# A change to a kernel

A Trainium2 kernel in Tile for eight cores. Each change is traced through the code before it is run; then its result is given, and at the end why.

## The inputs

From the reference program:

~~~python
kernel_name = 'mk_decoder_preln_d1_seqx_r4_23ee3c'
~~~

The reference program's inputs, by name, type and shape, before any split over the cores:

~~~text
x: bfloat16 [4, 512, 512]
ctx_512: bfloat16 [4, 512, 128]
L0_attn_weight_qkv: bfloat16 [3072, 512]
L0_attn_weight_proj: bfloat16 [512, 2048]
L0_ffn_gate_w: bfloat16 [8, 512]
L0_ffn_w1: bfloat16 [8, 352, 512]
L0_ffn_w2: bfloat16 [8, 352, 512]
L0_ffn_w3: bfloat16 [8, 512, 352]
L0_ffn_sw1: bfloat16 [704, 512]
L0_ffn_sw2: bfloat16 [704, 512]
L0_ffn_sw3: bfloat16 [512, 704]
~~~

## The kernel

This version passes the check below.

~~~python
from contextlib import ExitStack
from itertools import chain, islice
import numpy as np
import concourse.bass as bass
from concourse import mybir
from concourse.libnrt import PhysicalAddress, get_dma_mask_from_physical, logical_to_physical_core_id
F32 = mybir.dt.float32
BF = mybir.dt.bfloat16
I32 = mybir.dt.int32
ALU = mybir.AluOpType
ACT = mybir.ActivationFunctionType
AX = mybir.AxisListType
POOL = mybir.EngineType.Pool
GROUPS = [list(range(8))]
EPS = 1e-5
SC = 1.0 / float(np.sqrt(128.0))
XSC = 0.25
MAGIC = 0x5F1FFFF9
SEED_C, SEED_D = 0.703952253, 2.38924456
NB = 11
NS = 6
REC_LO, REC_HI = float(np.exp(-60.0)), float(np.exp(40.0))
def input_shard_spec():
    b = ("core_a", "core_b")
    return {
        "x": (b, None, None),
        "ctx_512": (b, None, None),
        "L0_attn_weight_qkv": ("hbm", None),
        "L0_attn_weight_proj": (None, "hbm"),
        "L0_ffn_w1": ("hbm", None, None),
        "L0_ffn_w2": ("hbm", None, None),
        "L0_ffn_w3": ("hbm", None, None),
    }
def phys_of_rank(arm, r):
    first = arm.logical - arm.logical % 8
    return logical_to_physical_core_id(first + r, arm.node_id_4, trn_type="TRN2")
def engines_between(a, b):
    mask = get_dma_mask_from_physical(a, b)
    return [e for e in range(16) if mask >> e & 1]
def transfer(sem, dst_phys, engines, src, dst):
    pa = PhysicalAddress.from_phys(dst_phys)
    return bass.RemoteDMATransfer(
        dma_engine_mask=sum(1 << e for e in engines),
        srcs=[src],
        dsts=[bass.Dst(dst, rid=pa.rid, pnc=pa.pnc, write_sem=sem.sem)],
        alu_op=bass.HOSTGEN_ALU_COPY,
    )
def merge(*streams, until=None):
    live = [[start, k, gen, rate] for k, (gen, start, rate) in enumerate(streams)]
    while live:
        live.sort(key=lambda e: (e[0], e[1]))
        cost = next(live[0][2], None)
        if cost is None:
            if live.pop(0)[2] is until:
                return
        else:
            live[0][0] += cost * live[0][3]
def kernel(tc, ins, outs):
    nc = tc.nc
    x_d, ctx_d = ins["x"], ins["ctx_512"]
    wqkv_d, wp_d = ins["L0_attn_weight_qkv"], ins["L0_attn_weight_proj"]
    gate_d = ins["L0_ffn_gate_w"]
    w1_d, w2_d, w3_d = ins["L0_ffn_w1"], ins["L0_ffn_w2"], ins["L0_ffn_w3"]
    sw1_d, sw2_d, sw3_d = ins["L0_ffn_sw1"], ins["L0_ffn_sw2"], ins["L0_ffn_sw3"]
    out = outs[0]
    pid = nc.partition_id()
    half = pid % 2
    comb_own = [nc.dram_tensor("comb_own%d" % i, (8, 128), BF).ap() for i in range(2)]
    comb_peer = [nc.dram_tensor("comb_peer%d" % i, (8, 128), BF).ap() for i in range(2)]
    es = ExitStack()
    with es:
        big = es.enter_context(tc.tile_pool(name="big", bufs=1))
        wk = es.enter_context(tc.tile_pool(name="wk", bufs=3))
        sml = es.enter_context(tc.tile_pool(name="sml", bufs=2))
        ps = es.enter_context(tc.psum_pool(name="ps", bufs=1))
        def sc_tile():
            return ps.tile([128, 2, 512], F32, name="sc", tag="sc", bufs=2)
        def mm(shape, dt=F32):
            return ps.tile(shape, dt, name="mm", tag="mm", bufs=3)
        def acc_tile():
            return ps.tile([128, 512], F32, name="acc", tag="acc", bufs=1)
        flip = [0]
        def evict(o, i, eng=None):
            if eng is None:
                flip[0] ^= 1
                eng = "v" if flip[0] else "s"
            if eng == "v":
                nc.vector.tensor_copy(o, i)
            else:
                nc.scalar.copy(o, i)
        xb = big.tile([128, 4, 512], BF, name="xb")
        x_v = x_d[0, :, :].rearrange("(b p) c -> p b c", p=128)
        wqT = big.tile([128, 6144], BF, name="wqT", tag="wqT")[:].rearrange("p (k r) -> p k r", k=4)
        pT = big.tile([128, 8, 512], BF, name="pT", tag="pT")
        cn = big.tile([128, 4, 128], BF, name="cn")
        gn = big.tile([8, 512], BF, name="gn")
        w1T = big.tile([128, 4, NB * 128], BF, name="w1T")
        w2T = big.tile([128, 4, NB * 128], BF, name="w2T")
        s1T = big.tile([128, 4, NS * 128], BF, name="s1T")
        s2T = big.tile([128, 4, NS * 128], BF, name="s2T")
        w3n = big.tile([128, 4, 1408], BF, name="w3n")
        s3n = big.tile([128, 4, 768], BF, name="s3n")
        s3T = big.tile([128, NS, 512], BF, name="s3T")
        nc.sync.dma_start(out=xb[:, 0, :], in_=x_v[:, 0, :])
        nc.scalar.dma_start(out=xb[:, 1, :], in_=x_v[:, 1, :])
        nc.scalar.preload_act_table_set("natural_log_exp_and_others")
        for k in range(2):
            rows = slice(k * 768, (k + 1) * 768)
            nc.sync.dma_start_transpose(out=wqT[:, :, rows], in_=wqkv_d[rows, :])
        nc.sync.dma_start(out=xb[:, 2:4, :], in_=x_v[:, 2:4, :])
        nc.sync.dma_start_transpose(out=pT[:], in_=wp_d[:, :])
        for t, d in ((s1T, sw1_d), (s2T, sw2_d)):
            nc.gpsimd.memset(t[:, :, 704:768], 0.0)
            nc.sync.dma_start_transpose(out=t[:, :, 0:704], in_=d[:, :])
        for t, d in ((w1T, w1_d), (w2T, w2_d)):
            nc.sync.dma_start_transpose(out=t[:], in_=d[:, :, :].flatten_outer_dims())
        nc.sync.dma_start(out=cn[:], in_=ctx_d[0, :, :].rearrange("(b p) c -> p b c", p=128))
        nc.sync.dma_start(out=gn[:], in_=gate_d[:, :])
        ident = big.tile([128, 128], BF, name="ident")
        nc.gpsimd.memset(ident[:], 0.0)
        nc.gpsimd.affine_select(
            out=ident[:], in_=ident[:], compare_op=ALU.not_equal, fill=1.0,
            base=0, pattern=[[-1, 128]], channel_multiplier=1,
        )
        ones = big.tile([128, 128], BF, name="ones")
        nc.vector.memset(ones[:], 1.0)
        keep = big.tile([128, 128], BF, name="keep")
        nc.gpsimd.memset(keep[:], 1.0)
        nc.gpsimd.affine_select(
            out=keep[:], in_=keep[:], compare_op=ALU.is_ge, fill=0.0,
            base=0, pattern=[[1, 128]], channel_multiplier=-1,
        )
        maskq = big.tile([128, 128], BF, name="maskq")
        nc.gpsimd.memset(maskq[:], 0.0)
        nc.gpsimd.affine_select(
            out=maskq[:], in_=maskq[:], compare_op=ALU.is_ge, fill=-1e30,
            base=0, pattern=[[-1, 128]], channel_multiplier=1,
        )
        gmask = big.tile([128, 8], F32, name="gmask")
        nc.gpsimd.memset(gmask[:], 1.0)
        nc.gpsimd.affine_select(
            out=gmask[:], in_=gmask[:], compare_op=ALU.is_ge, fill=0.0,
            base=0, pattern=[[-16, 8]], channel_multiplier=1,
        )
        nc.gpsimd.affine_select(
            out=gmask[:], in_=gmask[:], compare_op=ALU.is_ge, fill=0.0,
            base=15, pattern=[[16, 8]], channel_multiplier=-1,
        )
        epst = big.tile([128, 1], F32, name="epst")
        nc.vector.memset(epst[:], EPS)
        def ln_stats(src, tag):
            st = sml.tile([128, 6], F32, name="sta" + tag)
            mv = sml.tile([128, 1, 2], F32, name="mva" + tag)
            nc.vector.bn_stats(st[:], src)
            nc.vector.bn_aggr(mv[:, 0, :], st[:])
            return mv
        def ln_root_act(mv, tag):
            y = sml.tile([128, 1], F32, name="ya" + tag)
            nc.scalar.activation(y[:], mv[:, 0, 1:2], ACT.Ln, bias=epst[:])
            nc.scalar.activation(y[:], y[:], ACT.Exp, scale=-0.5)
            return y
        def ln_scale_act(src, tag):
            mv = ln_stats(src, tag)
            return mv, ln_root_act(mv, tag)
        def ln_scale(src, tag):
            st = sml.tile([128, 6], F32, name="st" + tag)
            mv = sml.tile([128, 1, 2], F32, name="mv" + tag)
            ve = sml.tile([128, 1], F32, name="ve" + tag)
            y = sml.tile([128, 1], F32, name="y" + tag)
            a = sml.tile([128, 1], F32, name="a" + tag)
            nv = sml.tile([128, 2], F32, name="nv" + tag)
            nc.vector.bn_stats(st[:], src)
            nc.vector.bn_aggr(mv[:, 0, :], st[:])
            v = nc.vector
            v.tensor_scalar(ve[:], mv[:, 0, 1:2], EPS, None, ALU.add)
            v.tensor_scalar(y[:].bitcast(I32), ve[:].bitcast(I32), 1, None, ALU.logical_shift_right)
            steps = ((-SEED_C, SEED_C * SEED_D), (-0.5, 1.5))
            for k, (c1, _) in enumerate(steps):
                v.tensor_scalar(nv[:, k:k + 1], mv[:, 0, 1:2], EPS, c1, ALU.add, ALU.mult)
            v.tensor_scalar(y[:].bitcast(I32), y[:].bitcast(I32), -1.0, float(MAGIC), ALU.mult, ALU.add)
            for k, (_, c0) in enumerate(steps):
                v.scalar_tensor_tensor(a[:], y[:], nv[:, k:k + 1], y[:], ALU.mult, ALU.mult)
                v.scalar_tensor_tensor(y[:], a[:], c0, y[:], ALU.add, ALU.mult)
            return mv, y
        def bad_flag(rec, n):
            ok = sml.tile([128, n], F32, name="ok%d" % n)
            cnt = sml.tile([128, 1], F32, name="cnt")
            cb16 = sml.tile([128, 1], BF, name="cb16")
            nc.vector.tensor_scalar(ok[:], rec, REC_LO, None, ALU.is_ge)
            nc.vector.scalar_tensor_tensor(ok[:], rec, REC_HI, ok[:], ALU.is_le, ALU.mult)
            nc.vector.tensor_reduce(cnt[:], ok[:], AX.X, ALU.min)
            nc.vector.tensor_copy(cb16[:], cnt[:])
            return cb16, n
        def misc(wide):
            return sc_tile()[:, 0, :] if wide else mm([128, 512])[:]
        def add_flag(cb16_n, wide=False):
            cb16, n = cb16_n
            fl = sml.tile([128, 1], I32, name="fl")
            count = misc(wide)[:, 0:1]
            nc.tensor.matmul(count, ones[:], cb16[:], start=True, stop=True)
            nc.vector.tensor_scalar(fl[:], count, 127.5, None, ALU.is_lt)
            tc.mark_branch_hint_location("redo%d" % n, "LikelyTaken")
            return fl, n
        def when_bad(fl_n):
            fl, n = fl_n
            flag = nc.values_load(fl[0:1, 0:1], min_val=0, max_val=1)
            return tc.If(flag, preferred_fallthrough_block=True, label="redo%d" % n)
        def row_softmax(s, n, scale):
            mx = wk.tile([128, 1], F32, name="mx", bufs=2)
            p = wk.tile([128, 512], BF, name="pr", bufs=1)
            nc.vector.reduce_max(mx[:], s, axis=AX.X)
            nc.vector.tensor_scalar(mx[:], mx[:], -scale, None, ALU.mult)
            nc.scalar.activation(p[:, 0:n], s, ACT.Exp, scale=scale, bias=mx[:])
            return p
        def to_keys(p, n):
            pt = mm([128, 4, 128], BF)
            o = wk.tile([128, 4, 128], BF, name="pts", bufs=1)
            for j in range(n):
                nc.tensor.transpose(pt[:, j, :], p[:, j * 128:(j + 1) * 128], ident[:])
            nc.vector.tensor_copy(o[:, 0:n, :], pt[:, 0:n, :])
            return o
        def transpose4(src, dst, eng, wide=False):
            t = misc(wide).bitcast(BF)[:, 0:512].rearrange("p (k t) -> p k t", k=4)
            for k in range(4):
                nc.tensor.transpose(t[:, k, :], src[:, k * 128:(k + 1) * 128], ident[:])
            evict(dst, t, eng)
        xn = [big.tile([128, 2, 512], BF, name="xn%d" % h, tag="xn") for h in range(2)]
        xnT = [big.tile([128, 4, 256], BF, name="xnT%d" % h) for h in range(2)]
        qT = [big.tile([128, 2, 8, 128], BF, name="qT%d" % h) for h in range(2)]
        kT = [big.tile([128, 2, 256], BF, name="kT%d" % h) for h in range(2)]
        va = [big.tile([128, 2, 2, 129], BF, name="va%d" % h) for h in range(2)]
        oT = [big.tile([128, 8, 128], BF, name="oT%d" % i, tag="oT%d" % (i % 2)) for i in range(4)]
        pb = [big.tile([128, 2, 512], BF, name="pb%d" % h) for h in range(2)]
        x2 = [big.tile([128, 512], F32, name="x2_%d" % h) for h in range(2)]
        x3 = [big.tile([128, 512], F32, name="x3_%d" % h) for h in range(2)]
        recv1 = [big.tile([128, 512], BF, name="recv1_%d" % h) for h in range(2)]
        rec = [big.tile([128, n], F32, name="rec%d" % n) for n in (16, 48, 32)]
        def norm1(h):
            stats = [ln_stats(xb[:, 2 * h + u, :], "1%d" % u) for u in range(2)]
            scales = [ln_root_act(mv, "1%d" % u) for u, mv in enumerate(stats)]
            for u in range(2):
                nc.vector.tensor_scalar(
                    xn[h][:, u, :], xb[:, 2 * h + u, :], stats[u][:, 0, 0:1], scales[u][:], ALU.subtract, ALU.mult
                )
        def norm1_T(h, eng, between=None):
            for u in range(2):
                if u and between:
                    between()
                transpose4(xn[h][:, u, :], xnT[h][:, :, u * 128:(u + 1) * 128], eng)
        wqTv = wqT.rearrange("p k (g r) -> p k g r", g=2)
        def qkv(h, engs):
            ne = [0]
            def ev(o, i):
                evict(o, i, engs[ne[0] % len(engs)])
                ne[0] += 1
            nc.gpsimd.memset(va[h][:, :, :, 128:129], 1.0)
            for g in range(2):
                t = mm([128, 2, 256])
                for k in range(4):
                    r0 = g * 768 + 512
                    nc.tensor.matmul(
                        t[:, 0, :], wqT[:, k, r0:r0 + 128], xnT[h][:, k, :], start=(k == 0), stop=(k == 3)
                    )
                ev(kT[h][:, g, :], t[:, 0, :])
                yield 0.53
                for a in range(2):
                    t = mm([128, 2, 256])
                    for u in range(2):
                        r0 = g * 768 + (2 * a + u) * 128
                        for k in range(4):
                            nc.tensor.matmul(
                                t[:, u, :], wqT[:, k, r0:r0 + 128], xnT[h][:, k, :], start=(k == 0), stop=(k == 3)
                            )
                    hd = g * 4 + 2 * a
                    ev(
                        qT[h][:, :, hd:hd + 2, :].rearrange("p b u t -> p u b t"),
                        t[:].rearrange("p u (b t) -> p u b t", b=2),
                    )
                    yield 1.05
            t = mm([128, 2, 2, 128])
            for u in range(2):
                for k in range(4):
                    nc.tensor.matmul(
                        t[:, u, :, :], xnT[h][:, k, u * 128:(u + 1) * 128], wqTv[:, k, :, 640:768],
                        start=(k == 0), stop=(k == 3),
                    )
            ev(va[h][:, :, :, 0:128], t[:])
            yield 1.05
        def attn_scores(i, g):
            p = wk.tile([128, 4, 4, 128], BF, name="p", bufs=3)
            for j0 in range(0, i + 1, 2):
                n = min(2, i + 1 - j0)
                s = sc_tile()
                for u in range(n):
                    j = j0 + u
                    nc.tensor.matmul(
                        s[:, u, :], kT[j // 2][:, g, (j % 2) * 128:(j % 2 + 1) * 128],
                        qT[i // 2][:, i % 2, 4 * g:4 * g + 4, :].rearrange("p r t -> p (r t)"),
                        start=True, stop=True,
                    )
                nc.scalar.activation(
                    p[:, j0:j0 + n, :, :].rearrange("p j r t -> p j (r t)"), s[:, 0:n, :], ACT.Exp, scale=SC
                )
            nc.vector.tensor_tensor(
                p[:, i, :, :], p[:, i, :, :], keep[:].unsqueeze(1).to_broadcast([128, 4, 128]), ALU.mult
            )
            return p
        def rec1_of(i):
            return rec[i // 2][:, (i % 2) * 8:(i % 2 + 1) * 8]
        def attn_values(i, g, p):
            on = wk.tile([128, 4, 128], BF, name="on")
            rc = rec1_of(i)
            for a in range(2):
                o = mm([128, 2, 129])
                for u in range(2):
                    for j in range(i + 1):
                        nc.tensor.matmul(
                            o[:, u, :], p[:, j, 2 * a + u, :], va[j // 2][:, j % 2, g, :],
                            start=(j == 0), stop=(j == i),
                        )
                hd = 4 * g + 2 * a
                nc.vector.reciprocal(rc[:, hd:hd + 2].unsqueeze(2), o[:, :, 128:129])
                nc.vector.tensor_tensor(
                    on[:, 2 * a:2 * a + 2, :], o[:, :, 0:128],
                    rc[:, hd:hd + 2].unsqueeze(2).to_broadcast([128, 2, 128]), ALU.mult,
                )
            return on
        def attn_out(i, g, on, eng=None):
            transpose4(on[:].rearrange("p r d -> p (r d)"), oT[i][:, 4 * g:4 * g + 4, :], eng)
        def proj(i):
            t = mm([128, 512])
            for hd in range(8):
                nc.tensor.matmul(t[:], oT[i][:, hd, :], pT[:, hd, :], start=(hd == 0), stop=(hd == 7))
            slot = half if i % 2 == 0 else 1 - half
            nc.vector.tensor_copy(pb[i // 2][:, bass.ds(slot, 1), :].rearrange("p s c -> p (s c)"), t[:])
        def attention_units(h, values_done=None):
            todo = [(2 * h + u, g) for u in range(2) for g in range(2)]
            s_q, v_q = [], []
            for n in range(len(todo) + 2):
                if n < len(todo):
                    i, g = todo[n]
                    s_q.append((i, g, attn_scores(i, g)))
                    yield 0.26 * (i + 1)
                if 1 <= n <= len(todo):
                    i, g, p = s_q[n - 1]
                    v_q.append((i, g, attn_values(i, g, p)))
                    if n == len(todo) and values_done:
                        values_done()
                    yield 0.27 * (i + 1)
                if n >= 2:
                    i, g, on = v_q[n - 2]
                    attn_out(i, g, on, "v")
                    yield 0.26
                    if g == 1:
                        proj(i)
                        yield 2.1
        def safe_attention(h):
            with tc.For_i(0, 2) as g, tc.For_i(0, 4) as r:
                hd, gg = bass.ds(g * 4 + r, 1), bass.ds(g, 1)
                for u in range(2):
                    i = 2 * h + u
                    n = (i + 1) * 128
                    s = sc_tile()
                    for j in range(i + 1):
                        nc.tensor.matmul(
                            s[:, 0, j * 128:(j + 1) * 128], qT[h][:, u, hd, :].rearrange("p h t -> p (h t)"),
                            kT[j // 2][:, gg, (j % 2) * 128:(j % 2 + 1) * 128].rearrange("p g t -> p (g t)"),
                            start=True, stop=(j < i),
                        )
                    nc.tensor.matmul(s[:, 0, i * 128:n], ident[:], maskq[:], start=False, stop=True)
                    pt = to_keys(row_softmax(s[:, 0, 0:n], n, SC), i + 1)
                    o = mm([128, 129])
                    for j in range(i + 1):
                        nc.tensor.matmul(
                            o[:], pt[:, j, :], va[j // 2][:, j % 2, gg, :].rearrange("p g d -> p (g d)"),
                            start=(j == 0), stop=(j == i),
                        )
                    r_ = wk.tile([128, 1], F32, name="r1", bufs=2)
                    on = wk.tile([128, 128], BF, name="on1", bufs=2)
                    nc.vector.reciprocal(r_[:], o[:, 128:129])
                    nc.vector.tensor_scalar(on[:], o[:, 0:128], r_[:], None, ALU.mult)
                    t = mm([128, 128], BF)
                    nc.tensor.transpose(t[:], on[:], ident[:])
                    nc.vector.tensor_copy(oT[i][:, hd, :].rearrange("p h t -> p (h t)"), t[:])
            for u in range(2):
                proj(2 * h + u)
        ctxT = big.tile([128, 512], BF, name="ctxT")
        vx = big.tile([128, 4, 8, 17], BF, name="vx")
        q2 = [big.tile([128, 4, 128], BF, name="q2_%d" % h) for h in range(2)]
        q2z = [big.tile([128, 8, 512], BF, name="q2z%d" % h, tag="q2z%d" % h) for h in range(2)]
        def context():
            t = mm([128, 512], BF)
            for tb in range(4):
                nc.tensor.transpose(t[:, tb * 128:(tb + 1) * 128], cn[:, tb, :], ident[:])
            evict(ctxT[:], t[:], "s")
            nc.gpsimd.memset(vx[:, :, :, 16:17], 1.0)
            nc.gpsimd.tensor_copy(vx[:, :, :, 0:16], cn[:].rearrange("p t (g d) -> p t g d", g=8))
        def add_own(h):
            nc.vector.tensor_tensor(
                x2[h][:], xb[:, bass.ds(2 * h + half, 1), :].rearrange("p s c -> p (s c)"), pb[h][:, 0, :], ALU.add
            )
        def norm2_rows(h):
            nc.vector.tensor_tensor(x2[h][:], x2[h][:], recv1[h][:], ALU.add)
            mv, y = ln_scale_act(x2[h][:], "2") if h == 0 else ln_scale(x2[h][:], "2")
            xn2 = wk.tile([128, 512], BF, name="xn2", bufs=1)
            nc.vector.tensor_scalar(
                xn2[:].rearrange("p (r g d) -> p g r d", r=4, g=8),
                x2[h][:].rearrange("p (g r d) -> p g r d", g=8, r=4),
                mv[:, 0, 0:1], y[:], ALU.subtract, ALU.mult,
            )
            return xn2
        def norm2_T(h, xn2):
            transpose4(xn2[:], q2[h][:], "v")
            for g in range(8):
                (nc.gpsimd if g in (5, 6, 7) else nc.vector).tensor_scalar(
                    q2z[h][:, g, :], q2[h][:].rearrange("p r t -> p (r t)"), gmask[:, g:g + 1], None, ALU.mult
                )
        def rec2_of(h):
            return rec[1][:, 16:48] if h == 0 else rec[2][:]
        def cross_units(h):
            rc = rec2_of(h).rearrange("p (g r) -> p g r", g=8)
            prev = None
            o = None
            for n in range(9):
                ps_ = []
                if n < 8:
                    for j0 in range(0, 4, 2):
                        s = sc_tile()
                        for u in range(2):
                            j = j0 + u
                            nc.tensor.matmul(
                                s[:, u, :], ctxT[:, j * 128:(j + 1) * 128], q2z[h][:, n, :], start=True, stop=True
                            )
                        px = wk.tile([128, 2, 4, 128], BF, name="px", bufs=5)
                        nc.scalar.activation(px[:].rearrange("p j r t -> p j (r t)"), s[:], ACT.Exp, scale=XSC)
                        ps_.append(px)
                        yield 0.52
                if prev is not None:
                    g = n - 1
                    if g % 4 == 0:
                        o = acc_tile()[:, 0:272].rearrange("p (g r d) -> p g r d", g=4, r=4) if h == 1 and g == 0 \
                            else mm([128, 4, 4, 17])[:]
                    for r in range(4):
                        for j in range(4):
                            nc.tensor.matmul(
                                o[:, g % 4, r, :], prev[j // 2][:, j % 2, r, :], vx[:, j, g, :],
                                start=(j == 0), stop=(j == 3),
                            )
                    if g % 4 == 3:
                        add_cross(h, g // 4, o, rc[:, g - 3:g + 1, :])
                    yield 0.45
                prev = ps_
        def add_cross(h, gq, o, rc):
            tmp = wk.tile([128, 4, 4, 16], F32, name="tmp", bufs=2)
            nc.vector.reciprocal(rc.unsqueeze(3), o[:, :, :, 16:17])
            nc.vector.tensor_tensor(
                tmp[:], o[:, :, :, 0:16], rc.unsqueeze(3).to_broadcast([128, 4, 4, 16]), ALU.mult
            )
            cols = slice(gq * 256, (gq + 1) * 256)
            nc.vector.tensor_tensor(x3[h][:, cols], x2[h][:, cols], tmp[:].rearrange("p g r d -> p (g r d)"), ALU.add)
        def safe_cross(h):
            qv = q2z[h][:].rearrange("p g (r t) -> p (g r) t", r=4)
            with tc.For_i(0, 8) as g, tc.For_i(0, 4) as r:
                s = sc_tile()
                nc.tensor.matmul(
                    s[:, 0, :], qv[:, bass.ds(g * 4 + r, 1), :].rearrange("p g t -> p (g t)"), ctxT[:],
                    start=True, stop=True,
                )
                pt = to_keys(row_softmax(s[:, 0, :], 512, XSC), 4)
                o = mm([128, 17])
                for j in range(4):
                    nc.tensor.matmul(
                        o[:], pt[:, j, :], vx[:, j, bass.ds(g, 1), :].rearrange("p g d -> p (g d)"),
                        start=(j == 0), stop=(j == 3),
                    )
                rc = wk.tile([128, 1], F32, name="r2", bufs=2)
                cols = bass.ds(g * 64 + r * 16, 16)
                nc.vector.reciprocal(rc[:], o[:, 16:17])
                nc.vector.scalar_tensor_tensor(x3[h][:, cols], o[:, 0:16], rc[:], x2[h][:, cols], ALU.mult, ALU.add)
        xT = [big.tile([128, 2, 4, 128], BF, name="xT%d" % h) for h in range(2)]
        gT = big.tile([128, 4, 8], BF, name="gT")
        cT = [big.tile([128, 128], BF, name="cT%d" % h) for h in range(2)]
        cpd = big.tile([128, 128], BF, name="cpd")
        nc.gpsimd.memset(cpd[:], 0.0)
        tv = big.tile([128, 8], F32, name="tv")
        nc.gpsimd.memset(tv[:], 3e38)
        def gate():
            t = mm([128, 4, 8], BF)
            for k in range(4):
                nc.tensor.transpose(t[:, k, :], gn[:, k * 128:(k + 1) * 128], ident[0:8, 0:8])
            evict(gT[:], t[:], "s")
        def norm3_rows(h):
            mv, y = ln_scale(x3[h][:], "3")
            xn3 = wk.tile([128, 512], BF, name="xn3", bufs=1)
            nc.vector.tensor_scalar(xn3[:], x3[h][:], mv[:, 0, 0:1], y[:], ALU.subtract, ALU.mult)
            return xn3
        def norm3_T(h, xn3, wide=True):
            transpose4(xn3[:], xT[h][:, 0, :, :], "v", wide)
        def norm3(h):
            norm3_T(h, norm3_rows(h))
        def router(h, wide=False):
            router_logits(h, wide)
            router_T(h, wide)
        def router_logits(h, wide=False):
            ls = sml.tile([128, 8], F32, name="ls")
            m8 = sml.tile([128, 8], F32, name="m8")
            mr = sml.tile([128, 8], F32, name="mr")
            ex = sml.tile([128, 8], F32, name="ex")
            sm = sml.tile([128, 1], F32, name="sm")
            lg = misc(wide)[:, 0:8]
            for k in range(4):
                nc.tensor.matmul(lg, xT[h][:, 0, k, :], gT[:, k, :], start=(k == 0), stop=(k == 3))
            nc.vector.tensor_copy(ls[:], lg)
            nc.vector.max(m8[:], ls[:])
            nc.vector.tensor_copy(tv[:, 0:2], m8[:, 0:2])
            nc.vector.match_replace(mr[:], tv[:], ls[:], 3e38)
            nc.vector.tensor_scalar(ls[:], ls[:], m8[:, 0:1], None, ALU.subtract)
            nc.scalar.activation(ex[:], ls[:], ACT.Exp)
            nc.vector.reduce_sum(sm[:], ex[:], axis=AX.X)
            nc.vector.reciprocal(sm[:], sm[:])
            nc.vector.tensor_scalar(mr[:], mr[:], 3e38, None, ALU.is_ge)
            nc.vector.scalar_tensor_tensor(cpd[:, 0:8], ex[:], sm[:], mr[:], ALU.mult, ALU.mult)
        def router_T(h, wide=False):
            t = misc(wide).bitcast(BF)[:, 0:128]
            nc.tensor.transpose(t, cpd[:], ident[:])
            evict(cT[h][:], t, "v")
        cbx = [[big.tile([128, NB, 128], BF, name="cbx%d_%d" % (h, s)) for s in range(2)] for h in range(2)]
        def spread_weights(h, slot, src):
            dst = cbx[h][slot]
            for e in range(4):
                row = src[bass.ds(half * 4 + e, 1), :]
                lo, hi = 352 * e, 352 * (e + 1)
                while lo < hi:
                    b, p = divmod(lo, 128)
                    if p == 0 and hi - lo >= 128:
                        n = (hi - lo) // 128
                        nc.sync.dma_start(out=dst[:, b:b + n, :], in_=row.unsqueeze(1).to_broadcast([128, n, 128]))
                        lo += n * 128
                    else:
                        m = min(128 - p, hi - lo)
                        nc.sync.dma_start(out=dst[p:p + m, b, :], in_=row.to_broadcast([m, 128]))
                        lo += m
        def pair_send(stream, pieces):
            dsts = [d for d, _ in pieces]
            with tc.collective(replica_groups=GROUPS, shared_outs=dsts, sems=1, stream=stream) as cc:
                for arm in tc.SwitchCoreId([POOL], n=128):
                    phys = arm.pa.phys
                    engs = engines_between(phys, phys ^ 1)
                    cut = 2 if len(pieces) > 1 else 0
                    cc.remote_dma_fused([
                        transfer(cc.sems[0], phys ^ 1, engs[cut:] if k == 0 else engs[:cut], s, d)
                        for k, (d, s) in enumerate(pieces)
                    ])
                cc.wait_inc(cc.sems[0], 16, acquire=dsts)
        def transpose_out_weights(w3T):
            for src, dst, nblk in ((s3n, s3T, NS), (w3n, w3T, NB)):
                for b in range(nblk):
                    t = mm([128, 4, 128], BF)
                    for cb in range(4):
                        nc.tensor.transpose(t[:, cb, :], src[:, cb, b * 128:(b + 1) * 128], ident[:])
                    evict(dst[:, b, :], t[:].rearrange("p k c -> p (k c)"), "v")
                    yield 0.26
        def ffn_units(xs, parts, ups_done=None):
            late = []
            def down():
                hw, n, b, w3, acc, first, last = late.pop(0)
                for u in range(n):
                    nc.tensor.matmul(
                        acc, hw[:, u, :], w3[:, b + u, :], start=(first and u == 0), stop=(last and u == n - 1)
                    )
                return 0.26 * n
            for wa, wb, w3, nblk, cb, acc, first, last in parts:
                for b in range(0, nblk, 2):
                    n = min(2, nblk - b)
                    h = mm([128, 2, 2, 128])
                    for u in range(n):
                        for v, w in ((0, wa), (1, wb)):
                            for k in range(4):
                                nc.tensor.matmul(
                                    h[:, u, v, :], w[:, k, (b + u) * 128:(b + u + 1) * 128], xs[:, k, :],
                                    start=(k == 0), stop=(k == 3),
                                )
                    th = wk.tile([128, 4, 128], F32, name="th")
                    hT = wk.tile([128, 4, 128], BF, name="hT")
                    nc.scalar.activation(th[:, 0:n, :], h[:, 0:n, 0, :], ACT.Tanh, scale=0.5)
                    nc.vector.scalar_tensor_tensor(th[:, 0:n, :], th[:, 0:n, :], 1.0, h[:, 0:n, 0, :], ALU.add, ALU.mult)
                    nc.vector.scalar_tensor_tensor(hT[:, 0:n, :], th[:, 0:n, :], 0.5, h[:, 0:n, 1, :], ALU.mult, ALU.mult)
                    hw = hT
                    if cb is not None:
                        hw = wk.tile([128, 4, 128], BF, name="hw")
                        nc.gpsimd.tensor_tensor(hw[:, 0:n, :], hT[:, 0:n, :], cb[:, b:b + n, :], ALU.mult)
                    late.append((hw, n, b, w3, acc, first and b == 0, last and b + n == nblk))
                    if last and b + n == nblk and ups_done is not None:
                        ups_done.append(True)
                    yield 0.53 * n
                    if len(late) > 2:
                        yield down()
            while late:
                yield down()
        def ffn_quads(parts, done, left):
            late = []
            def down(hw, n, b, w3, accs, c, first, last):
                w = 512 // len(accs)
                for u in range(n):
                    nc.tensor.matmul(
                        accs[c], hw[:, u, :], w3[:, b + u, c * w:(c + 1) * w],
                        start=(first and u == 0), stop=(last and u == n - 1),
                    )
            def pop():
                k, args, accs, ends = late.pop(0)
                for c in range(len(accs)):
                    down(*args, accs, c, *ends)
                if k is not None:
                    done[k]()
            for k, (xs, (b0, b1), wa, wb, w3, _, cb, accs, first, last) in enumerate(parts):
                for b in range(b0, b1, 4):
                    n = min(4, b1 - b)
                    h = sc_tile()[:].rearrange("p a (u v t) -> p (a u) v t", u=2, v=2)
                    for u in range(n):
                        for v, w in ((0, wa), (1, wb)):
                            for kk in range(4):
                                nc.tensor.matmul(
                                    h[:, u, v, :], w[:, kk, (b + u) * 128:(b + u + 1) * 128], xs[:, kk, :],
                                    start=(kk == 0), stop=(kk == 3),
                                )
                    if k == 0 and b == b0:
                        yield
                    if len(late) > 1:
                        pop()
                    th = wk.tile([128, 4, 128], F32, name="th")
                    hT = wk.tile([128, 4, 128], BF, name="hT")
                    nc.scalar.activation(th[:, 0:n, :], h[:, 0:n, 0, :], ACT.Tanh, scale=0.5)
                    nc.vector.scalar_tensor_tensor(th[:, 0:n, :], th[:, 0:n, :], 1.0, h[:, 0:n, 0, :], ALU.add, ALU.mult)
                    nc.vector.scalar_tensor_tensor(hT[:, 0:n, :], th[:, 0:n, :], 0.5, h[:, 0:n, 1, :], ALU.mult, ALU.mult)
                    hw = hT
                    if cb is not None:
                        hw = wk.tile([128, 4, 128], BF, name="hw")
                        nc.vector.tensor_tensor(hw[:, 0:n, :], hT[:, 0:n, :], cb[:, b:b + n, :], ALU.mult)
                    end = b + n == b1
                    late.append((k if end else None, (hw, n, b, w3), accs, (first and b == b0, last and end)))
            for c in range(len(late[-1][2])):
                left.append([lambda a=args, t=accs, c=c, e=ends: down(*a, t, c, *e) for _, args, accs, ends in late])
        def shared(acc, first, last):
            return (s1T, s2T, s3T, NS, None, acc, first, last)
        w3T_ = []
        def experts(h, slot, acc, first, last):
            return (w1T, w2T, w3T_[0], NB, cbx[h][slot], acc, first, last)
        def warm(n):
            t = acc_tile()
            for _ in range(n):
                nc.tensor.matmul(t[:, 0:128], ones[:], ones[:], start=True, stop=True)
        with tc.manual_schedule(engines={mybir.EngineType.DVE, mybir.EngineType.PE, mybir.EngineType.Activation}):
            warm(36)
            norm1(0)
            norm1_T(0, "v", lambda: warm(4))
            warm(6)
            q0 = qkv(0, "s")
            for _ in range(5):
                next(q0)
            norm1(1)
            merge((q0, 0, 1))
        norm1_T(1, "v")
        q1 = qkv(1, "sv")
        fl = []
        PE = {mybir.EngineType.PE}
        att0 = attention_units(0, lambda: fl.append(bad_flag(rec[0][:], 16)))
        att1 = attention_units(1, lambda: fl.append(bad_flag(rec[1][:, 0:16], 16)))
        merge((islice(att0, 12), 0, 1), (q1, 0, 1.4))
        with tc.manual_schedule(engines=PE):
            next(att1)
            next(att0)
            fl = add_flag(fl.pop())
            next(att1)
            next(att0)
        with when_bad(fl):
            safe_attention(0)
        add_own(0)
        with tc.manual_schedule(engines={POOL}):
            pair_send("e1a", [(recv1[0][:], pb[0][:, 1, :])])
            nc.gpsimd.memset(s3n[:], 0.0)
            nc.gpsimd.memset(w3n[:, :, 0:1], 0.0)
            nc.sync.dma_start(out=s3n[:, :, 0:704], in_=sw3_d[:, :].rearrange("(b p) i -> p b i", p=128))
            for cb in range(4):
                nc.sync.dma_start(
                    out=w3n[:, cb, :].rearrange("p (e i) -> p e i", e=4),
                    in_=w3_d[:, cb * 128:(cb + 1) * 128, :].rearrange("e p i -> p e i"),
                )
        def norm2(h):
            xn2 = norm2_rows(h)
            yield 0
            norm2_T(h, xn2)
            yield 0.3
        w3T = big.tile([128, 6144], BF, name="w3T", tag="wqT")[:].rearrange("p (b c) -> p b c", c=512)
        w3T_.append(w3T)
        down_T = transpose_out_weights(w3T)
        context()
        gate()
        cross0, cross1 = chain(norm2(0), cross_units(0)), cross_units(1)
        fl = []
        merge((islice(att1, 10), 0, 1), (islice(cross0, 16), 6, 1), (islice(down_T, 4), 8, 6))
        with tc.manual_schedule(engines=PE):
            fl = add_flag(fl.pop())
            for _ in att1:
                pass
        with when_bad(fl):
            safe_attention(1)
        add_own(1)
        pair_send("e1b", [(recv1[1][:], pb[1][:, 1, :])])
        merge((cross0, 0, 1), (islice(down_T, 6), 0, 4), (norm2(1), 3, 1))
        with tc.manual_schedule(engines=PE):
            fl = bad_flag(rec[1][:, 16:48], 32)
            xn3 = norm3_rows(0)
            for k in range(10):
                next(cross1)
                next(down_T, None)
                if k == 5:
                    fl = add_flag(fl)
            norm3_T(0, xn3, False)
        with when_bad(fl):
            safe_cross(0)
            norm3(0)
        recv3 = [big.tile([128, 512], BF, name="recv3_%d" % h) for h in range(2)]
        yp = [pb[h][:, 0, :] for h in range(2)]
        own0 = acc_tile()
        def step(gen, cost):
            while cost > 0:
                cost -= next(gen, 1e9)
        def stream():
            yield from ffn_units(
                xT[0][:, 0, :, :], [shared(own0[:], True, False), experts(0, 0, own0[:], False, True)]
            )
            nc.vector.tensor_tensor(x3[0][:], x3[0][:], own0[:], ALU.add)
            peer0 = acc_tile()
            yield from ffn_units(xT[0][:, 1, :, :], [experts(0, 1, peer0[:], True, True)], ups_done)
            evict(yp[0], peer0[:], "s")
        ups_done = []
        st = stream()
        with tc.manual_schedule(engines={mybir.EngineType.DVE, mybir.EngineType.PE}):
            router_logits(0)
            step(st, 1)
            step(cross1, 1.4)
            step(st, 2)
            router_T(0)
        pair_send("e2a", [(xT[0][:, 1, :, :], xT[0][:, 0, :, :]), (comb_peer[0], cT[0][0:8, :])])
        nc.sync.dma_start(out=comb_own[0], in_=cT[0][0:8, :])
        spread_weights(0, 0, comb_own[0])
        spread_weights(0, 1, comb_peer[0])
        merge((st, 0, 1), (cross1, 0, 0.7), until=cross1)
        with tc.manual_schedule(engines=PE):
            fl = bad_flag(rec[2][:], 32)
            xn3 = norm3_rows(1)
            step(st, 3)
            fl = add_flag(fl, True)
            step(st, 2.5)
            norm3_T(1, xn3)
            step(st, 0.5)
        with when_bad(fl):
            safe_cross(1)
            norm3(1)
        fin0 = big.tile([128, 512], BF, name="fin0")
        fin1 = [big.tile([128, 256], BF, name="fin1_%d" % c) for c in range(2)]
        out_v = out[:, :, :].rearrange("b (i h p) c -> i h p b c", h=2, i=2)
        def gather(name, h, pieces, engines):
            collected = [every for _, every, _ in pieces]
            with tc.collective(replica_groups=GROUPS, shared_outs=collected, sems=len(pieces), stream=name) as cc:
                for arm in tc.SwitchCoreId([POOL], n=512):
                    rank, phys = arm.logical % 8, arm.pa.phys
                    dst = phys_of_rank(arm, 0)
                    if rank == 0:
                        cc.wait_entry_barrier(synchronizes=collected)
                    for sem, (mine, every, cols) in zip(cc.sems, pieces):
                        if rank:
                            cc.remote_dma_fused([
                                transfer(sem, dst, engines_between(phys, dst)[:8], mine, every[:, rank, :])
                            ])
                        else:
                            cc.wait_inc(sem, 56, acquire=[every])
            for mine, every, cols in pieces:
                got = every.rearrange("p (b h) c -> p h b c", h=2)
                engines[0].dma_start(out=out_v[h, 0][:, 0:1, cols], in_=mine.unsqueeze(1))
                engines[0].dma_start(out=out_v[h, 1][:, :, cols], in_=got[:, 1, :, :])
                engines[1].dma_start(out=out_v[h, 0][:, 1:4, cols], in_=got[:, 0, 1:4, :])
        with tc.manual_schedule():
            step(st, 1)
            router_logits(1, True)
            while not ups_done:
                next(st)
            router_T(1, True)
            pair_send("e2b", [(xT[1][:, 1, :, :], xT[1][:, 0, :, :]), (comb_peer[1], cT[1][0:8, :])])
            nc.sync.dma_start(out=comb_own[1], in_=cT[1][0:8, :])
            spread_weights(1, 1, comb_peer[1])
            spread_weights(1, 0, comb_own[1])
            own1, peer1 = [mm([128, 256]) for _ in range(2)], mm([128, 512])
            own1, peer1 = [t[:] for t in own1], [peer1[:]]
            def send_first():
                nc.vector.tensor_tensor(fin0[:], x3[0][:], recv3[0][:], ALU.add)
                gather("g0", 0, [(fin0[:], pT[:], slice(0, 512))], [nc.sync, nc.sync])
            def send_peer():
                evict(yp[1], peer1[0], "s")
                pair_send("e3b", [(recv3[1][:], yp[1])])
            own_x, peer_x = xT[1][:, 0, :, :], xT[1][:, 1, :, :]
            left = []
            quads = ffn_quads([
                (own_x, (0, 4), *shared(own1, True, False)),
                (peer_x, (0, NB), *experts(1, 1, peer1, True, True)),
                (own_x, (0, NB), *experts(1, 0, own1, False, False)),
                (own_x, (4, NS), *shared(own1, False, True)),
            ], [send_first, send_peer, lambda: None], left)
            next(quads)
            for _ in st:
                pass
            pair_send("e3a", [(recv3[0][:], yp[0])])
            for _ in quads:
                pass
            for c in range(2):
                left[c].pop(0)()
                nc.tensor.matmul(own1[c], ident[:], recv3[1][:, c * 256:(c + 1) * 256], start=False, stop=False)
                left[c].pop(0)()
                cols = slice(c * 256, (c + 1) * 256)
                nc.vector.tensor_tensor(fin1[c][:], x3[1][:, cols], own1[c], ALU.add)
            gather("g1", 1, [
                (fin1[c][:], q2z[c][:, :, 0:256], slice(c * 256, (c + 1) * 256)) for c in range(2)
            ], [nc.sync, nc.scalar])
~~~

## The check

Each version is built for the chip and then run in the instruction-level simulator with its race detector on. The run must end, and the outputs must be finite and agree with the reference within bounds. A version can fail by a data race, a semaphore race, a deadlock, NaN or inf, wrong values, a read of memory that it has not written, or a refusal by the build. The simulator fills memory that was never written with NaN and refuses most reads of bytes that still belong to an earlier tile. Tile gives a tile its slot at its first write; tiles of one tag take their slots in the order in which the code first writes them, while other ready work may be reordered; a deadlock over slots is found when the kernel is built. The race detector takes semaphore waits and drains, with what follows from them, as order. Queue order serves between TensorE's matmuls and transposes, except in the row-tile case below; on another engine it does not order a compute instruction's write after an earlier compute instruction's read, whatever the distance. It also counts as data races, when nothing orders them, two engines on one PSUM bank and 32-partition quadrant, reads included; two matmuls from different row tiles of one tiling mode into one bank and quadrant; and two Pool instructions in which different Q7 cores both read or both write the same 16 partitions, the cores being counted from each operand's start partition. A wait on an engine's compute instruction covers its earlier compute instructions. Most reads of SBUF or PSUM bytes last written under another tensor's name are refused, padding included.

## Change 1, to the kernel above

~~~diff
--- before.py
+++ after.py
@@ -146,6 +146,11 @@
             out=gmask[:], in_=gmask[:], compare_op=ALU.is_ge, fill=0.0,
             base=15, pattern=[[16, 8]], channel_multiplier=-1,
         )
+        gat1 = [big.tile([128, 8, 256], BF, name="gat1_%d" % c) for c in range(2)]
+        for t in gat1:
+            nc.gpsimd.memset(t[:], 0.0)
+        pmask = big.tile([128, 2], F32, name="pmask")
+        nc.vector.tensor_reduce(pmask[:], gmask[:].rearrange("p (i e) -> p e i", e=2), AX.X, ALU.add)
         epst = big.tile([128, 1], F32, name="epst")
         nc.vector.memset(epst[:], EPS)
         def ln_stats(src, tag):
@@ -387,7 +392,7 @@
         ctxT = big.tile([128, 512], BF, name="ctxT")
         vx = big.tile([128, 4, 8, 17], BF, name="vx")
         q2 = [big.tile([128, 4, 128], BF, name="q2_%d" % h) for h in range(2)]
-        q2z = [big.tile([128, 8, 512], BF, name="q2z%d" % h, tag="q2z%d" % h) for h in range(2)]
+        q2z = [big.tile([128, 2, 512], BF, name="q2z%d" % h) for h in range(2)]
         def context():
             t = mm([128, 512], BF)
             for tb in range(4):
@@ -411,61 +416,65 @@
             return xn2
         def norm2_T(h, xn2):
             transpose4(xn2[:], q2[h][:], "v")
-            for g in range(8):
-                (nc.gpsimd if g in (5, 6, 7) else nc.vector).tensor_scalar(
-                    q2z[h][:, g, :], q2[h][:].rearrange("p r t -> p (r t)"), gmask[:, g:g + 1], None, ALU.mult
+            for e in range(2):
+                nc.vector.tensor_scalar(
+                    q2z[h][:, e, :], q2[h][:].rearrange("p r t -> p (r t)"), pmask[:, e:e + 1], None, ALU.mult
                 )
         def rec2_of(h):
             return rec[1][:, 16:48] if h == 0 else rec[2][:]
         def cross_units(h):
-            rc = rec2_of(h).rearrange("p (g r) -> p g r", g=8)
+            rc = rec2_of(h).rearrange("p (i e r) -> p e i r", e=2, r=4)
             prev = None
             o = None
             for n in range(9):
-                ps_ = []
+                ps_ = None
                 if n < 8:
-                    for j0 in range(0, 4, 2):
-                        s = sc_tile()
-                        for u in range(2):
-                            j = j0 + u
+                    e, j = divmod(n, 4)
+                    s = [sc_tile() for _ in range(2)]
+                    for i in range(4):
+                        rows = slice(32 * i, 32 * i + 32)
+                        nc.tensor.matmul(
+                            s[i // 2][:, i % 2, :], ctxT[rows, j * 128:(j + 1) * 128], q2z[h][rows, e, :],
+                            start=True, stop=True,
+                        )
+                    ps_ = []
+                    for a in range(2):
+                        px = wk.tile([128, 2, 4, 128], BF, name="px", bufs=6)
+                        nc.scalar.activation(px[:].rearrange("p j r t -> p j (r t)"), s[a][:], ACT.Exp, scale=XSC)
+                        ps_.append(px)
+                    yield 0.5
+                if prev is not None:
+                    e, j = divmod(n - 1, 4)
+                    if j == 0:
+                        o = acc_tile()[:, 0:272].rearrange("p (g r d) -> p g r d", g=4, r=4) if h == 1 and e == 0 \
+                            else mm([128, 4, 4, 17])[:]
+                    for i in range(4):
+                        for r in range(4):
                             nc.tensor.matmul(
-                                s[:, u, :], ctxT[:, j * 128:(j + 1) * 128], q2z[h][:, n, :], start=True, stop=True
+                                o[:, i, r, :], prev[i // 2][:, i % 2, r, :], vx[:, j, 2 * i + e, :],
+                                start=(j == 0 and i == 0 and r == 0), stop=(j == 3), skip_group_check=True,
                             )
-                        px = wk.tile([128, 2, 4, 128], BF, name="px", bufs=5)
-                        nc.scalar.activation(px[:].rearrange("p j r t -> p j (r t)"), s[:], ACT.Exp, scale=XSC)
-                        ps_.append(px)
-                        yield 0.52
-                if prev is not None:
-                    g = n - 1
-                    if g % 4 == 0:
-                        o = acc_tile()[:, 0:272].rearrange("p (g r d) -> p g r d", g=4, r=4) if h == 1 and g == 0 \
-                            else mm([128, 4, 4, 17])[:]
-                    for r in range(4):
-                        for j in range(4):
-                            nc.tensor.matmul(
-                                o[:, g % 4, r, :], prev[j // 2][:, j % 2, r, :], vx[:, j, g, :],
-                                start=(j == 0), stop=(j == 3),
-                            )
-                    if g % 4 == 3:
-                        add_cross(h, g // 4, o, rc[:, g - 3:g + 1, :])
-                    yield 0.45
+                    if j == 3:
+                        add_cross(h, e, o, rc[:, e])
+                    yield 0.4
                 prev = ps_
-        def add_cross(h, gq, o, rc):
+        def add_cross(h, e, o, rc):
             tmp = wk.tile([128, 4, 4, 16], F32, name="tmp", bufs=2)
             nc.vector.reciprocal(rc.unsqueeze(3), o[:, :, :, 16:17])
             nc.vector.tensor_tensor(
                 tmp[:], o[:, :, :, 0:16], rc.unsqueeze(3).to_broadcast([128, 4, 4, 16]), ALU.mult
             )
-            cols = slice(gq * 256, (gq + 1) * 256)
-            nc.vector.tensor_tensor(x3[h][:, cols], x2[h][:, cols], tmp[:].rearrange("p g r d -> p (g r d)"), ALU.add)
+            to, own = (t[h][:].rearrange("p (i e c) -> p e i c", e=2, c=64)[:, e] for t in (x3, x2))
+            nc.vector.tensor_tensor(to, own, tmp[:].rearrange("p i r d -> p i (r d)"), ALU.add)
         def safe_cross(h):
-            qv = q2z[h][:].rearrange("p g (r t) -> p (g r) t", r=4)
             with tc.For_i(0, 8) as g, tc.For_i(0, 4) as r:
                 s = sc_tile()
-                nc.tensor.matmul(
-                    s[:, 0, :], qv[:, bass.ds(g * 4 + r, 1), :].rearrange("p g t -> p (g t)"), ctxT[:],
-                    start=True, stop=True,
+                qz = wk.tile([128, 128], BF, name="qz", bufs=1)
+                nc.vector.tensor_scalar(
+                    qz[:], q2[h][:, bass.ds(r, 1), :].rearrange("p r t -> p (r t)"), gmask[:, bass.ds(g, 1)],
+                    None, ALU.mult,
                 )
+                nc.tensor.matmul(s[:, 0, :], qz[:], ctxT[:], start=True, stop=True)
                 pt = to_keys(row_softmax(s[:, 0, :], 512, XSC), 4)
                 o = mm([128, 17])
                 for j in range(4):
@@ -693,11 +702,13 @@
         w3T = big.tile([128, 6144], BF, name="w3T", tag="wqT")[:].rearrange("p (b c) -> p b c", c=512)
         w3T_.append(w3T)
         down_T = transpose_out_weights(w3T)
-        context()
-        gate()
-        cross0, cross1 = chain(norm2(0), cross_units(0)), cross_units(1)
+        def prepare():
+            context()
+            gate()
+            yield 0.5
+        cross0, cross1 = chain(prepare(), norm2(0), cross_units(0)), cross_units(1)
         fl = []
-        merge((islice(att1, 10), 0, 1), (islice(cross0, 16), 6, 1), (islice(down_T, 4), 8, 6))
+        merge((islice(att1, 10), 0, 1), (islice(cross0, 12), 5, 1), (islice(down_T, 4), 8, 6))
         with tc.manual_schedule(engines=PE):
             fl = add_flag(fl.pop())
             for _ in att1:
@@ -710,10 +721,10 @@
         with tc.manual_schedule(engines=PE):
             fl = bad_flag(rec[1][:, 16:48], 32)
             xn3 = norm3_rows(0)
-            for k in range(10):
+            for k in range(7):
                 next(cross1)
                 next(down_T, None)
-                if k == 5:
+                if k == 3:
                     fl = add_flag(fl)
             norm3_T(0, xn3, False)
         with when_bad(fl):
@@ -819,5 +830,5 @@
                 cols = slice(c * 256, (c + 1) * 256)
                 nc.vector.tensor_tensor(fin1[c][:], x3[1][:, cols], own1[c], ALU.add)
             gather("g1", 1, [
-                (fin1[c][:], q2z[c][:, :, 0:256], slice(c * 256, (c + 1) * 256)) for c in range(2)
+                (fin1[c][:], gat1[c][:], slice(c * 256, (c + 1) * 256)) for c in range(2)
             ], [nc.sync, nc.scalar])
~~~

### Trace

1. Hunks in order.
 a. `gat1`: two [128,8,256] BF tiles, zeroed on Pool. `pmask` [128,2] F32: a DVE reduce of `gmask`.
 b. `q2z` shrinks to [128,2,512] and loses its explicit tag.
 c. `norm2_T`: two DVE multiplies instead of eight split over DVE and Pool.
 d. `cross_units`: K=32 matmuls into two `sc` tiles (four banks), `px` bufs 6, one accumulation bank held over four units.
 e. `add_cross`: strided columns. `safe_cross`: new `qz`, dynamic column of `gmask`.
 f. `prepare()` moves `context()` and `gate()` into `cross0`; islice 16→12; loop 10→7; flag at k 5→3.
 g. The last gather collects into `gat1`.

2. `gmask[p,g]` is 1 for 16g ≤ p ≤ 16g+15. `"p (i e) -> p e i"` with e=2 gives [128,2,4]; the X reduce leaves [128,2], the shape of `pmask`. It is 1 where p//16 has parity e. Input and output are F32, so no low-precision sum. Both affine_selects precede the reduce, and Tile puts the semaphore between Pool and DVE.

3. Does K=32 compute the same scores? Partition c = 16g+d in both `ctxT` and `q2` (the `(r g d)` layout makes each transposed block k equal r). Rows 32i..32i+31 hold groups 2i and 2i+1, and `q2z[h][rows, e, :]` keeps group 2i+e. The result is [128 keys of block j, 512 (r t)], as before. Starts 0/32/64/96 are the row positions that the Trainium skill's TensorE page allows. bf16 operands in SBUF and 512 fp32 in one bank are legal.

4. Can two row tiles meet in one bank? `s[i // 2][:, i % 2, :]`: an `sc` tile is 4 KiB, two banks; i=0..3 take four distinct banks. Banks in total: sc 4, mm 3, acc 1, making 8. For unit n+1 a slot is reused only after the ACT Exp that read it, and that Exp waited for unit n's matmuls. A PE write from another row tile is therefore ordered through ACT, whichever way the slots rotate. ACT reading `s[0]` while PE writes `s[1]` touches different banks. The value matmuls are all K=128 and go to `mm` or `acc`. No conflict here.

5. Accumulation: `start=(j == 0 and i == 0 and r == 0)`. The output is 16 groups of 17 columns, 1088 bytes in one bank. The first matmul clears the whole bank on four quadrants (M=128). The other fifteen j=0 matmuls use disjoint columns, find clear bits and overwrite; j=1..3 add. This is the Trainium skill's PSUM idiom of `first_mm` on only the first matmul issued there. PE queue order keeps it first. Every one of the 272 columns is written before `add_cross`.

6. Trips: n=0 makes scores (e=0,j=0). n=1 makes (0,1) and accumulates (0,0) with `vx[:, 0, 2*i + 0, :]`. n=4 scores (1,0), accumulates (0,3), runs `add_cross` e=0. n=5 opens a new `o`. n=8 only accumulates (1,3) and closes e=1. `px`: two live from `prev` plus two new, against six slots.

7. `add_cross`: `rc[:, e]` is [128,4,4]; the flat index i·8+e·4+r covers all 32 over e=0,1, so `bad_flag` reads only written cells. Columns i·128+e·64+c equal 64·(2i+e)+c, the old head order. `tmp` as `p i (r d)` is [128,4,64], matching both views. `x3` is fully covered.

8. Yield counts. `cross0`: prepare 1, norm2 2, then 1+2·7+1=16. Twelve items reach n=4's second yield, after `add_cross` e=0, so no `mm` tile is held across `safe_attention(1)`. `down_T` has 6+11=17 blocks: 4+6+7=17. Does the seventeenth finish? Each eviction stands before its yield, so yes, `w3T` is complete.

9. Could `acc` deadlock? `cross1` after seven nexts stands at n=3's second yield with `o` in `acc` (bufs 1). `step(st, 1)` emits one up block (1.06) and no down. `step(cross1, 1.4)` takes 0.5, then 0.4 with `add_cross` e=0, then 0.5, which frees `acc`. `step(st, 2)` brings `late` to 3 without a down. `own0` is first written later still. The e=1 `o` takes one `mm` slot, leaving two for the FFN and router.

10. Does `while not ups_done: next(st)` run out? `cross1` now leaves about 2.6·0.7=1.8 of merge time, so `st` gets about 3.2+2+3+2.5+0.5+1, near 12. The own stage alone costs 3.18+1.56+5.83+2.86=13.4 and the peer ups follow, so the loop ends on `ups_done` normally. After it no up needs `mm`, so `own1` and `peer1` can take all three.

11. `gat1`: `memset(t[:], 0.0)` writes all 8·256 elements under that name, so the output DMAs on nonzero ranks, and slot 0 on rank 0, read written bytes. Seven senders on eight engines make 56. `every[:, rank, :]` is [128,256], like `fin1`. Nothing else uses the tiles, so dropping the `q2z` alias removes a hazard instead of a needed wait.

12. Space: `q2z` −12 KiB, `gat1` +8 KiB, `px` +2 KiB, `qz` 256 B, `pmask` small: a net fall.

13. `safe_cross`: `q2[h]` is its own bufs=1 tile, still intact. `qz` is written by DVE, then read by PE under Tile's semaphores. `qz.T @ ctxT` gives [t, 512 keys]. The scalar `gmask[:, bass.ds(g, 1)]` is a [128,1] pointer at a register offset; the Trainium skill does not say whether that field takes one. The printed code uses dynamic columns only for tensor operands, so this stays an open build risk.

14. `prepare` runs ahead of `norm2(0)` in the same chain, so `ctxT`, `vx` and `gT` are written before the first score and before the router. With the Pool multiplies gone, `q2z` has DVE as its only writer, and PE waits on it.

15. No fault was followed to a failure. The riskiest new access is the four row-tiled matmuls into PSUM; `s[i // 2][:, i % 2, :]` closes it with one bank each and an ACT read before reuse. What remains is builder acceptance of the dynamic scalar. The forecast is that the version passes.

Verdict before the run: it passes the check (chance of passing: 80 in 100).

### Result

The version passed the check.

## Why change 1 passed

A near version read memory that it had not written, or went out of bounds:

~~~text
concourse.bass_interp.WorkerFailure: Worker process crashed during simulation: 2 (exit code 1), 3 (exit code 1), 4 (exit code 1), 5 (exit code 1), 6 (exit code 1), 7 (exit code 1), 8 (exit code 1)
Worker 2 raised RuntimeError: Attempt to read data for sbuf tensor gat1_0_2486 (id: 246) accessed memory that's uninitialized
(The other workers' errors are in this exception's `raised`, and on stderr.)
~~~

From that version to this one:

~~~diff
--- before.py
+++ after.py
@@ -147,4 +147,7 @@
             base=15, pattern=[[16, 8]], channel_multiplier=-1,
         )
+        gat1 = [big.tile([128, 8, 256], BF, name="gat1_%d" % c) for c in range(2)]
+        for t in gat1:
+            nc.gpsimd.memset(t[:], 0.0)
         pmask = big.tile([128, 2], F32, name="pmask")
         nc.vector.tensor_reduce(pmask[:], gmask[:].rearrange("p (i e) -> p e i", e=2), AX.X, ALU.add)
@@ -767,5 +770,4 @@
             norm3(1)
         fin0 = big.tile([128, 512], BF, name="fin0")
-        gat1 = [big.tile([128, 8, 256], BF, name="gat1_%d" % c) for c in range(2)]
         fin1 = [big.tile([128, 256], BF, name="fin1_%d" % c) for c in range(2)]
         out_v = out[:, :, :].rearrange("b (i h p) c -> i h p b c", h=2, i=2)
~~~

The easiest place to break was the last gather's new destination. `every` is a local tile on all eight cores, but only rank 0 receives into it. The printed `nc.sync` and `nc.scalar` DMAs after the collective stand outside the arms, so every rank reads `got[:, 1, :, :]` and `got[:, 0, 1:4, :]`.

Before the change the destination was `q2z[c][:, :, 0:256]`, whose bytes `norm2_T` had written on each core under that name. The separate `gat1` loses that write, and `nc.gpsimd.memset(t[:], 0.0)` replaces it.

The near version allocates `gat1` beside `fin0` without a memset. Worker 2 then reports `gat1_0_2486` as "uninitialized", and workers 2 to 8 crash while worker 1 is not listed. That fits seven ranks that receive nothing, with worker 1 likely rank 0. The deciding rule is the check's: most reads of bytes never written are refused, and these output DMAs' reads are among them.

Rank 0 survives without the memset because the slots read are 1, 3, 5, 7 and 2, 4, 6, exactly those the seven senders fill.

The row-tiled scores hold because `s[i // 2][:, i % 2, :]` gives each row tile its own bank, and the Exp reads it before reuse.

On a chip. No chip run of this version is shown, and a pass in the simulator leaves that open.

The trace in hindsight. The forecast was right. Step 11 decided it: it tied the memset to the output DMAs on nonzero ranks, which is the near version's failure. Step 4 closed the other real risk.

False in step 11: "and slot 0 on rank 0, read written bytes". Slot 0 is read by no printed DMA, since `got` takes slots 1, 3, 5, 7 and 2, 4, 6, and the first output block comes from `mine`. Overstated there: dropping the alias "removes a hazard instead of a needed wait". No needed wait is lost, but the alias had supplied the initial bytes, and the version with it passed the check, race detector included.

The pass settles step 13's doubt for the builder: `gmask[:, bass.ds(g, 1)]` was accepted as a scalar. Whether any run entered `safe_cross` is not shown.

To carry over. When a gather destination that reused an already written tile becomes a tile of its own, check that every rank which reads it afterwards, not only the receiving one, has written those bytes under the new name.
